# A change to a kernel

A Trainium2 kernel in Tile for eight cores. Each change is traced through the code before it is run; then its result is given, and at the end why.

## The inputs

From the reference program:

~~~python
kernel_name = 'mk_conv_attn_hybrid_d2_conv_nchw128_f0c822'
~~~

The reference program's inputs, by name, type and shape, before any split over the cores:

~~~text
x: bfloat16 [8, 128, 48, 48]
L0_conv_Wq: bfloat16 [128, 128]
L0_conv_bq: bfloat16 [128]
L0_conv_Wk: bfloat16 [128, 128]
L0_conv_bk: bfloat16 [128]
L0_conv_Wv: bfloat16 [128, 128]
L0_conv_bv: bfloat16 [128]
L0_conv_se_w1: bfloat16 [8, 128]
L0_conv_se_w2: bfloat16 [128, 8]
L0_conv_gamma: bfloat16 [1]
L1_ffn_router_w: bfloat16 [128, 8]
L1_ffn_router_b: bfloat16 [8]
L1_ffn_expert_w: bfloat16 [8, 128, 128]
L1_ffn_expert_b: bfloat16 [8, 128]
~~~

## The kernel

This version passes the check below. Parts that the changes do not touch are left out, as marked.

~~~python
from contextlib import ExitStack
from concourse import mybir, bass, masks
F32 = mybir.dt.float32
BF = mybir.dt.bfloat16
U32 = mybir.dt.uint32
ALU = mybir.AluOpType
ACT = mybir.ActivationFunctionType
N = 2304
C = 128
NB = N // 128
E = 8
L1_CHUNKS = [3] * 6
# ... lines 13 to 18 stand in the diff
    res, s = [], 0
    for n in sizes:
        res.append((s, n))
        s += n
    return res
def kernel(tc, ins, outs):
    nc = tc.nc
# ... lines 26 to 40 stand in the diff
            return tl
        x_sb = const.tile([C, N], BF, name="x_sb")
        xv = ins["x"].rearrange("b c h w -> (b c) (h w)")
# ... lines 44 to 48 left out
        blank = const.tile([C, 512], BF, name="blank")
        nc.vector.memset(blank[:], 0.0)
        def keep_warm(n, cols):
            wp = misc([C, 512])
# ... lines 53 to 56 left out
        bq = load("bq", [C, 1], ins["L0_conv_bq"][:].unsqueeze(1))
        wv = load("wv", [C, C], ins["L0_conv_Wv"][:, :])
        gam = load("gam", [C, 1], ins["L0_conv_gamma"][:].unsqueeze(0).to_broadcast([C, 1]))
        bv = load("bv", [C, 1], ins["L0_conv_bv"][:].unsqueeze(1))
        w1 = load("w1", [8, C], ins["L0_conv_se_w1"][:, :])
        w2 = load("w2", [C, 8], ins["L0_conv_se_w2"][:, :])
        rw = load("rw", [C, E], ins["L1_ffn_router_w"][:, :])
        rb = load("rb", [C, E], ins["L1_ffn_router_b"][:].unsqueeze(0).to_broadcast([C, E]))
        we = load("we", [C, E, C], ins["L1_ffn_expert_w"][:, :, :].rearrange("e d c -> d e c"))
# ... lines 66 to 72 stand in the diff
        nc.gpsimd.affine_select(out=g3, in_=g3, pattern=[[-4, 32], [0, 4]], compare_op=ALU.is_ge, fill=0.0,
                                base=0, channel_multiplier=1)
        nc.gpsimd.affine_select(out=g3, in_=g3, pattern=[[4, 32], [0, 4]], compare_op=ALU.is_ge, fill=0.0,
                                base=3, channel_multiplier=-1)
        gmat2 = const.tile([C, C], F32, name="gmat2")
        nc.gpsimd.tensor_scalar(gmat2[:], gmat[:], 1.0 / 1536.0, None, op0=ALU.mult)
# ... lines 79 to 83 left out
        ident = const.tile([C, C], BF, name="ident")
        masks.make_identity(nc, ident[:])
        identf = const.tile([C, C], F32, name="identf")
        nc.gpsimd.tensor_copy(identf[:], ident[:])
        iota8 = const.tile([C, E], U32, name="iota8")
# ... lines 89 to 93 left out
        stats = const.tile([C, 4, 6], F32, name="stats")
# ... lines 95 to 114 left out
        at = const.tile([C, C], BF, name="at")
# ... lines 116 to 118 left out
        ve = const.tile([C, 1], F32, name="ve")
        rstd = const.tile([C, 1], F32, name="rstd")
        xn = const.tile([C, N], BF, name="xn")
        def xn_chunk(k):
            sl = slice(k * 384, (k + 1) * 384)
            nc.vector.tensor_scalar(xn[:, sl], x_sb[:, sl], gst[:, 0:1], rstd[:, 0:1],
                                    op0=ALU.subtract, op1=ALU.mult)
        def fold_weights():
            nc.tensor.matmul(aps[:], lhsT=wq[:], rhs=wk[:], start=True, stop=True)
            nc.scalar.copy(at[:], aps[:])
            abps = misc([C, 1])
            nc.tensor.matmul(abps[:], lhsT=wk[:], rhs=bq[:], start=True, stop=True)
            nc.scalar.copy(ab[:], abps[:])
        def fold_values():
            wvps = misc([C, C], BF)
# ... lines 134 to 154 stand in the diff
        ym = const.tile([C, 1], F32, name="ym")
        h1 = const.tile([8, 1], F32, name="h1")
        yr = const.tile([C, 1], F32, name="yr")
# ... lines 158 to 160 left out
        def se_weights():
            w1ps = misc([C, 8], BF)
            nc.tensor.transpose(w1ps[:], w1[:], ident[0:8, 0:8])
            nc.vector.tensor_copy(w1t[:], w1ps[:])
            w2ps = misc([8, C], BF)
            nc.tensor.transpose(w2ps[:], w2[:], ident[:])
            nc.vector.tensor_copy(w2t[:], w2ps[:])
        def se_means():
            nc.gpsimd.tensor_add(ym[:], asum[:, 0, 0:1], asum[:, 1, 0:1])
            nc.gpsimd.tensor_scalar(ym[:], ym[:], 1.0 / 2304.0, gst[:, 0:1], op0=ALU.mult, op1=ALU.subtract)
# ... lines 171 to 185 stand in the diff
            nc.gpsimd.tensor_scalar(beta[:], yr[:], gst[:, 2:3], gbv[:, 0:1], op0=ALU.mult, op1=ALU.add)
        def xr_scale(k):
            sl = slice(k * 384, (k + 1) * 384)
            nc.gpsimd.tensor_scalar(xr[:, sl], x_sb[:, sl], alpha[:, 0:1], beta[:, 0:1], op0=ALU.mult, op1=ALU.add)
# ... lines 190 to 212 stand in the diff
        sT = const.tile([C, N], BF, name="sT")
        t2 = const.tile([C, NB, C], F32, name="t2")
        every = const.tile([C, 8, N], BF, name="every")
        rlall = const.tile([C, NB], F32, name="rlall")
        varall = const.tile([C, NB], F32, name="varall")
        nc.gpsimd.memset(gTs[:], 0.0)
        ones = const.tile([C, 1], BF, name="ones")
# ... lines 220 to 256 stand in the diff
            nc.sync.dma_start(out=out.rearrange("r c h w -> c r (h w)")[:, :, sl], in_=every[:, :, sl])
        def guard_count():
            ok = const.tile([C, NB], F32, name="ok")
            okb = const.tile([C, NB], BF, name="okb")
# ... lines 261 to 268 stand in the diff
            inc = cc.remote_dma_broadcast_einops(seen[:].unsqueeze(2), mine[:], remote_sem=recv,
                                                 repeat="R p f -> S p R f")
            cc.wait_inc(recv, inc, acquire=[seen[:]])
        def guard_flag():
# ... lines 273 to 275 left out
            nc.vector.tensor_scalar(bad[:], tot[:], 8.0 * N - 0.5, None, op0=ALU.is_lt)
            state["bad"] = bad
        def recompute():
# ... lines 279 to 285 stand in the diff
                neg = small.tile([C, 1], F32, name="neg", tag="neg")
                nc.vector.reduce_max(neg[:], row[:], axis=mybir.AxisListType.X)
                nc.vector.tensor_scalar_mul(neg[:], neg[:], -1.0)
                nc.scalar.activation(prow[:], row[:], ACT.Exp, bias=neg[:, 0:1])
                av = ps_av.tile([C, MAXB, 129], F32, name="av", tag="av")
                for k in range(6):
                    tp = misc([C, 384], BF)
                    for b in range(3):
                        j = k * 3 + b
                        nc.tensor.transpose(tp[:, b * 128:(b + 1) * 128], prow[:, j * 128:(j + 1) * 128], ident[:])
                    pt = ppool.tile([C, 512], BF, name="p", tag="p")
                    nc.vector.tensor_copy(pt[:, 0:384], tp[:])
                    for b in range(3):
                        j = k * 3 + b
                        nc.tensor.matmul(av[:, 0, :], lhsT=pt[:, b * 128:(b + 1) * 128], rhs=vals[:, j, 0:129],
                                         start=(j == 0), stop=(j == NB - 1))
                rl = small.tile([C, MAXB], F32, name="rl", tag="rl")
# ... lines 303 to 309 stand in the diff
                nc.tensor.transpose(tp[:, 0:128], dst, ident[:])
                nc.vector.tensor_copy(dst_t, tp[:, 0:128])
            tb = const.tile([C, 1, C], F32, name="tb")
            sb = const.tile([C, C], BF, name="sb")
            with tc.For_i(0, NB) as ib:
                av, rl = attend(ib, g, xn, v)
                nc.vector.scalar_tensor_tensor(tb[:, 0, :], av[:, 0, 0:128], rl[:, 0:1],
                                               xrt[:, bass.ds(ib, 1), :].rearrange("p a c -> p (a c)"),
                                               op0=ALU.mult, op1=ALU.add)
                nc.vector.tensor_copy(t[:, bass.ds(ib, 1), :], tb[:])
                normed_transpose(tb, sb[:], sT[:, bass.ds(ib * 128, 128)])
                nc.vector.tensor_copy(s[:, bass.ds(ib, 1), 0:128], sb[:].unsqueeze(1))
            with tc.For_i(0, NB) as ib:
                av, rl = attend(ib, sT, sT, s)
                nc.vector.scalar_tensor_tensor(tb[:, 0, :], av[:, 0, 0:128], rl[:, 0:1],
                                               t[:, bass.ds(ib, 1), :].rearrange("p a c -> p (a c)"),
                                               op0=ALU.mult, op1=ALU.add)
# ... lines 327 to 333 stand in the diff
                nc.scalar.copy(gT[0:E, 0:128], gtp[:, 0:128])
                yw = ywpool.tile([C, E, C], BF, name="yw", tag="yw")
# ... lines 336 to 342 stand in the diff
                for e in range(E):
                    nc.tensor.matmul(op[:, 0, :], lhsT=yw[:, e, :], rhs=ident[:], start=False, stop=(e == E - 1))
# ... lines 345 to 415 stand in the diff
            else:
# ... lines 417 to 508 stand in the diff
        def accumulate(i):
            layer, k, b0, nb, js = steps[i]
            if js[0] == 0:
                avs[layer, k] = ps_av.tile([C, MAXB, 129], F32, name="av", tag="av")
            av = avs[layer, k]
            p = ptiles.pop(i)
            vals = v if layer == 1 else s
            for n, j in enumerate(js):
                for b in range(nb):
# ... lines 518 to 529 stand in the diff
            nc.vector.tensor_copy(gst[:], gps[:])
            nc.gpsimd.tensor_tensor(rstd[:], ve[:], mhalf[:, 0:1], op=ALU.pow)
            se_means()
            fold_weights()
            fold_values()
# ... lines 535 to 584 stand in the diff
~~~

## The check

Each version is built for the chip and then run in the instruction-level simulator with its race detector on. The run must end, and the outputs must be finite and agree with the reference within bounds. A version can fail by a data race, a semaphore race, a deadlock, NaN or inf, wrong values, a read of memory that it has not written, or a refusal by the build. The simulator fills memory that was never written with NaN and refuses most reads of bytes that still belong to an earlier tile. Tile gives a tile its slot at its first write; tiles of one tag take their slots in the order in which the code first writes them, while other ready work may be reordered; a deadlock over slots is found when the kernel is built.

## Change 1, to the kernel above

~~~diff
--- before.py
+++ after.py
@@ -13,6 +13,7 @@
 L2_CHUNKS = [3, 3, 3, 2, 2, 2, 2, 1]
 MAXB = 3
 LOOKAHEAD = 2
+POOL_SUMS = 13
 def input_shard_spec():
     return {"x": (("core_a", "core_b", "hbm"), None, None, None)}
 def spans(sizes):
@@ -26,15 +27,17 @@
     out = outs[0]
     with ExitStack() as st:
         const = st.enter_context(tc.sbuf_pool(name="const", bufs=1))
-        small = st.enter_context(tc.sbuf_pool(name="small", bufs=4))
-        work = st.enter_context(tc.sbuf_pool(name="work", bufs=5))
-        ywpool = st.enter_context(tc.sbuf_pool(name="yw", bufs=10))
+        small = st.enter_context(tc.sbuf_pool(name="small", bufs=16))
+        work = st.enter_context(tc.sbuf_pool(name="work", bufs=9))
+        ywpool = st.enter_context(tc.sbuf_pool(name="yw", bufs=NB))
         ppool = st.enter_context(tc.sbuf_pool(name="pp", bufs=8))
-        ps_s = st.enter_context(tc.psum_pool(name="ps_s", bufs=3))
         ps_av = st.enter_context(tc.psum_pool(name="ps_av", bufs=2))
-        ps_m = st.enter_context(tc.psum_pool(name="ps_m", bufs=3))
-        def misc(shape, dt=F32):
-            return ps_m.tile(shape, dt, name="misc", tag="misc")
+        banks = [st.enter_context(tc.psum_pool(name=f"bank{n}", bufs=1)) for n in range(6)]
+        turn = [0]
+        def misc(shape, dt=F32, bank=None):
+            if bank is None:
+                bank = turn[0] = (turn[0] + 1) % len(banks)
+            return banks[bank].tile(shape, dt, name="misc", tag="misc")
         def load(name, shape, src, eng=None, dt=BF):
             tl = const.tile(shape, dt, name=name)
             (eng or nc.sync).dma_start(out=tl[:], in_=src)
@@ -66,7 +69,7 @@
         eb = const.tile([C, C], BF, name="eb")
         nc.gpsimd.memset(eb[:], 0.0)
         nc.sync.dma_start(out=eb[0:E, :], in_=ins["L1_ffn_expert_b"][:, :])
-        gTs = const.tile([C, 5, 384], BF, name="gTs")
+        gTs = const.tile([C, len(L2_CHUNKS), 384], BF, name="gTs")
         gmat = const.tile([C, C], F32, name="gmat")
         nc.gpsimd.memset(gmat[:], 1.0 / 6.0)
         g3 = gmat[:].rearrange("p (q r) -> p q r", r=4)
@@ -134,21 +137,26 @@
             nc.tensor.transpose(wvps[:], wv[:], ident[:])
             nc.vector.tensor_scalar_mul(wvt[:], wvps[:], gam[:, 0:1])
         g = const.tile([C, N], BF, name="g")
-        def g_chunk(k):
+        def g_chunk(k, bank=None):
             sl = slice(k * 384, (k + 1) * 384)
-            gp = misc([C, 384])
+            gp = misc([C, 384], bank=bank)
             nc.tensor.matmul(gp[:], lhsT=at[:], rhs=xn[:, sl], start=True, stop=True)
+            return gp
+        def g_store(k, gp):
+            sl = slice(k * 384, (k + 1) * 384)
             if k == 0:
                 nc.scalar.activation(g[:, sl], gp[:], ACT.Identity, bias=ab[:, 0:1])
             else:
                 nc.vector.tensor_scalar_add(g[:, sl], gp[:], ab[:, 0:1])
-        def v_chunk(k):
-            vp = misc([C, 3, C])
+        def v_chunk(k, bank=None):
+            vp = misc([C, 3, C], bank=bank)
             for b in range(3):
                 j = k * 3 + b
                 nc.tensor.matmul(vp[:, b, :], lhsT=xn[:, j * 128:(j + 1) * 128], rhs=wvt[:], start=True, stop=True)
+            return vp
+        def v_store(k, vp):
             nc.vector.tensor_copy(v[:, k * 3:(k + 1) * 3, 0:128], vp[:])
-        xr = const.tile([C, N], F32, name="xr")
+        xr = const.tile([C, N], BF, name="xr")
         xrt = const.tile([C, NB, C], F32, name="xrt")
         w1t = const.tile([C, 8], F32, name="w1t")
         w2t = const.tile([8, C], F32, name="w2t")
@@ -171,15 +179,20 @@
             nc.gpsimd.tensor_scalar(yr[:], mv[:, 0:1], 2.0 / 3.0, ym[:, 0:1], op0=ALU.mult, op1=ALU.add)
             nc.gpsimd.tensor_mul(ym[:], yr[:], rstd[:])
             nc.gpsimd.tensor_mul(gbv[:], gam[:], bv[:])
-        def se_hidden():
-            h1p = misc([8, 1])
+        ysig = const.tile([C, 1], F32, name="ysig")
+        def se_hidden(bank):
+            h1p = misc([8, 1], bank=bank)
             nc.tensor.matmul(h1p[:], lhsT=w1t[:], rhs=ym[:], start=True, stop=True)
+            return h1p
+        def se_relu(h1p):
             nc.vector.tensor_scalar_max(h1[:], h1p[:], 0.0)
-        def se_gate():
-            h2p = misc([C, 1])
+        def se_gate(bank):
+            h2p = misc([C, 1], bank=bank)
             nc.tensor.matmul(h2p[:], lhsT=w2t[:], rhs=h1[:], start=True, stop=True)
-            ysig = const.tile([C, 1], F32, name="ysig")
+            return h2p
+        def se_tanh(h2p):
             nc.scalar.activation(ysig[:], h2p[:], ACT.Tanh, scale=0.5)
+        def se_affine():
             nc.gpsimd.tensor_scalar(ysig[:], ysig[:], 0.5, 0.5, op0=ALU.mult, op1=ALU.add)
             nc.gpsimd.tensor_mul(yr[:], ysig[:], rstd[:])
             nc.gpsimd.tensor_scalar(alpha[:], yr[:], 1.0, None, op0=ALU.add)
@@ -190,23 +203,26 @@
         def halve_experts():
             nc.gpsimd.tensor_scalar(we[:], we[:], 0.5, None, op0=ALU.mult)
             nc.gpsimd.tensor_scalar(eb[0:E, :], eb[0:E, :], 0.5, None, op0=ALU.mult)
-        def xr_chunk(k):
-            xp = misc([C, 3, C])
+        def xr_chunk(k, bank):
+            xp = misc([C, 3, C], BF, bank=bank)
             for b in range(3):
                 j = k * 3 + b
-                nc.tensor.transpose(xp[:, b, :], xr[:, j * 128:(j + 1) * 128], identf[:])
+                nc.tensor.transpose(xp[:, b, :], xr[:, j * 128:(j + 1) * 128], ident[:])
+            return xp
+        def xr_store(k, xp):
             nc.vector.tensor_copy(xrt[:, k * 3:(k + 1) * 3, :], xp[:])
         def row_stats(src, b0, nb):
             mvb = small.tile([C, MAXB, 2], F32, name="mvb", tag="mvb")
             s6 = small.tile([C, MAXB, 6], F32, name="s6", tag="s6")
-            for b in range(nb):
+            ve_ = small.tile([C, MAXB], F32, name="ve_", tag="ve_")
+            rs = small.tile([C, MAXB], F32, name="rs", tag="rs")
+            def sums(b=0):
                 nc.vector.bn_stats(s6[:, b, :], src[:, b0 + b, :])
-            for b in range(nb):
+            def moments(b=0):
                 nc.vector.bn_aggr(mvb[:, b, :], s6[:, b, :])
-            ve_ = small.tile([C, MAXB], F32, name="ve_", tag="ve_")
-            nc.vector.tensor_scalar_add(ve_[:, 0:nb], mvb[:, 0:nb, 1], 1e-5)
-            rs = small.tile([C, MAXB], F32, name="rs", tag="rs")
-            return mvb, ve_, rs
+            def eps():
+                nc.vector.tensor_scalar_add(ve_[:, 0:nb], mvb[:, 0:nb, 1], 1e-5)
+            return mvb, ve_, rs, [sums, moments, eps]
         def row_rstd(ve_, rs, nb):
             nc.gpsimd.tensor_tensor(rs[:, 0:nb], ve_[:, 0:nb], mhalf[:, 0:nb], op=ALU.pow)
         t = const.tile([C, NB, C], F32, name="t")
@@ -220,37 +236,55 @@
         nc.gpsimd.memset(ones[:], 1.0)
         seen = const.tile([1, 8], F32, name="seen")
         mine = const.tile([1, 1], F32, name="mine")
-        def pick_experts(hT, nb):
-            lp = misc([C, MAXB, E])
-            for b in range(nb):
-                nc.tensor.matmul(lp[:, b, :], lhsT=hT[:, b * 128:(b + 1) * 128], rhs=rw[:], start=True, stop=True)
-            lg = small.tile([C, MAXB, E], F32, name="lg", tag="lg")
-            nc.vector.tensor_add(lg[:, 0:nb], lp[:, 0:nb], rb[:].unsqueeze(1).to_broadcast([C, nb, E]))
-            top = small.tile([C, MAXB, 8], F32, name="top", tag="top")
-            idx = small.tile([C, MAXB, 8], U32, name="idx", tag="idx")
-            for b in range(nb):
-                nc.vector.max(top[:, b, :], lg[:, b, :])
-            dd = small.tile([C, MAXB], F32, name="dd", tag="dd")
-            nc.vector.tensor_sub(dd[:, 0:nb], top[:, 0:nb, 0], top[:, 0:nb, 1])
-            th = small.tile([C, 2 * MAXB], F32, name="th", tag="th")
-            nc.scalar.activation(th[:, 0:nb], dd[:, 0:nb], ACT.Tanh, scale=0.5)
-            nc.scalar.activation(th[:, nb:2 * nb], dd[:, 0:nb], ACT.Tanh, scale=-0.5)
-            for b in range(nb):
-                nc.vector.max_index(idx[:, b, :], top[:, b, :], lg[:, b, :])
-            eq = small.tile([C, 2 * MAXB, E], F32, name="eq", tag="eq")
-            nc.vector.tensor_tensor(eq[:, 0:2 * nb].rearrange("p (r b) e -> p r b e", r=2),
-                                    iota8[:].unsqueeze(1).unsqueeze(1).to_broadcast([C, 2, nb, E]),
-                                    idx[:, 0:nb, 0:2].rearrange("p b r -> p r b").unsqueeze(3).to_broadcast([C, 2, nb, E]),
-                                    op=ALU.is_equal)
-            return th, eq
-        def gate_values(th, eq, gates, nb):
-            eqv = eq[:, 0:2 * nb]
-            nc.vector.scalar_tensor_tensor(eqv, th[:, 0:2 * nb].unsqueeze(2).to_broadcast([C, 2 * nb, E]), 1.0, eqv,
-                                           op0=ALU.add, op1=ALU.mult)
-            g32 = small.tile([C, MAXB, E], F32, name="g32", tag="g32")
-            nc.vector.tensor_add(g32[:, 0:nb], eq[:, 0:nb], eq[:, nb:2 * nb])
-            nc.vector.tensor_copy(gates[:, 0:nb], g32[:, 0:nb])
-            return g32
+        class Router:
+            def __init__(self, hT, gates, nb):
+                self.hT, self.gates, self.nb = hT, gates, nb
+                self.lg = small.tile([C, MAXB, E], F32, name="lg", tag="lg")
+                self.top = small.tile([C, MAXB, 8], F32, name="top", tag="top")
+                self.dd = small.tile([C, MAXB], F32, name="dd", tag="dd")
+                self.th = small.tile([C, 2 * MAXB], F32, name="th", tag="th")
+                self.idx = small.tile([C, MAXB, 8], U32, name="idx", tag="idx")
+                self.eq = small.tile([C, 2 * MAXB, E], F32, name="eq", tag="eq")
+                self.g32 = small.tile([C, MAXB, E], F32, name="g32", tag="g32")
+            def logits(self, bank=None):
+                lp = misc([C, MAXB, E], bank=bank)
+                for b in range(self.nb):
+                    nc.tensor.matmul(lp[:, b, :], lhsT=self.hT[:, b * 128:(b + 1) * 128], rhs=rw[:],
+                                     start=True, stop=True)
+                return lp
+            def add_bias(self, lp):
+                nb = self.nb
+                nc.vector.tensor_add(self.lg[:, 0:nb], lp[:, 0:nb], rb[:].unsqueeze(1).to_broadcast([C, nb, E]))
+            def maxima(self):
+                for b in range(self.nb):
+                    nc.vector.max(self.top[:, b, :], self.lg[:, b, :])
+            def margin(self):
+                nb = self.nb
+                nc.vector.tensor_sub(self.dd[:, 0:nb], self.top[:, 0:nb, 0], self.top[:, 0:nb, 1])
+            def tanhs(self):
+                nb = self.nb
+                nc.scalar.activation(self.th[:, 0:nb], self.dd[:, 0:nb], ACT.Tanh, scale=0.5)
+                nc.scalar.activation(self.th[:, nb:2 * nb], self.dd[:, 0:nb], ACT.Tanh, scale=-0.5)
+            def indices(self):
+                for b in range(self.nb):
+                    nc.vector.max_index(self.idx[:, b, :], self.top[:, b, :], self.lg[:, b, :])
+            def places(self):
+                nb = self.nb
+                nc.vector.tensor_tensor(
+                    self.eq[:, 0:2 * nb].rearrange("p (r b) e -> p r b e", r=2),
+                    iota8[:].unsqueeze(1).unsqueeze(1).to_broadcast([C, 2, nb, E]),
+                    self.idx[:, 0:nb, 0:2].rearrange("p b r -> p r b").unsqueeze(3).to_broadcast([C, 2, nb, E]),
+                    op=ALU.is_equal)
+            def weigh(self):
+                nb = self.nb
+                eqv = self.eq[:, 0:2 * nb]
+                nc.vector.scalar_tensor_tensor(eqv, self.th[:, 0:2 * nb].unsqueeze(2).to_broadcast([C, 2 * nb, E]),
+                                               1.0, eqv, op0=ALU.add, op1=ALU.mult)
+            def combine(self):
+                nb = self.nb
+                nc.vector.tensor_add(self.g32[:, 0:nb], self.eq[:, 0:nb], self.eq[:, nb:2 * nb])
+            def rounded(self):
+                nc.vector.tensor_copy(self.gates[:, 0:self.nb], self.g32[:, 0:self.nb])
         def gather_to_out(cc, recv, part, sl):
             inc = cc.remote_dma_broadcast_einops(every[:, :, sl], part, remote_sem=recv, repeat="R p f -> S p R f")
             cc.wait_inc(recv, inc, acquire=[every[:, :, sl]])
@@ -261,8 +295,12 @@
             nc.vector.tensor_scalar(ok[:], rlall[:], 1e-25, None, op0=ALU.is_ge)
             nc.vector.scalar_tensor_tensor(ok[:], rlall[:], 1e25, ok[:], op0=ALU.is_le, op1=ALU.mult)
             nc.vector.scalar_tensor_tensor(okb[:], varall[:], 2e-5, ok[:], op0=ALU.is_ge, op1=ALU.mult)
-            fl = misc([1, NB])
-            nc.tensor.matmul(fl[:], lhsT=ones[:], rhs=okb[:], start=True, stop=True)
+            state["okb"] = okb
+        def guard_sum(bank):
+            fl = misc([1, NB], bank=bank)
+            nc.tensor.matmul(fl[:], lhsT=ones[:], rhs=state["okb"][:], start=True, stop=True)
+            return fl
+        def guard_mine(fl):
             nc.vector.reduce_sum(mine[:], fl[:], axis=mybir.AxisListType.X)
         def guard_share():
             recv = cc.sems[len(L2_CHUNKS)]
@@ -279,7 +317,7 @@
             def attend(ib, queries, keys, vals):
                 row, prow = xr, x_sb
                 for k in range(6):
-                    sp = ps_s.tile([C, 512], F32, name="sp", tag="sp")
+                    sp = misc([C, 512])
                     nc.tensor.matmul(sp[:, 0:384], lhsT=queries[:, bass.ds(ib * 128, 128)], rhs=keys[:, k * 384:(k + 1) * 384],
                                      start=True, stop=True)
                     nc.vector.tensor_copy(row[:, k * 384:(k + 1) * 384], sp[:, 0:384])
@@ -303,7 +341,9 @@
                 nc.vector.reciprocal(rl[:, 0:1], av[:, 0, 128:129])
                 return av, rl
             def normed_transpose(src, dst, dst_t):
-                mvb, ve_, rs = row_stats(src, 0, 1)
+                mvb, ve_, rs, parts = row_stats(src, 0, 1)
+                for part in parts:
+                    part()
                 row_rstd(ve_, rs, 1)
                 nc.vector.tensor_scalar(dst, src[:, 0, :], mvb[:, 0, 0:1], rs[:, 0:1], op0=ALU.subtract, op1=ALU.mult)
                 tp = misc([C, 384], BF)
@@ -327,7 +367,10 @@
                 hT = work.tile([C, 384], BF, name="hT", tag="hT")
                 normed_transpose(tb, sb[:], hT[:, 0:128])
                 gates = small.tile([C, MAXB, E], BF, name="gates", tag="gates")
-                g32 = gate_values(*pick_experts(hT, 1), gates, 1)
+                rt = Router(hT, gates, 1)
+                rt.add_bias(rt.logits())
+                for part in (rt.maxima, rt.margin, rt.tanhs, rt.indices, rt.places, rt.weigh, rt.combine, rt.rounded):
+                    part()
                 gtp = misc([E, 384], BF)
                 nc.tensor.transpose(gtp[:, 0:128], gates[:, 0, :], ident[:])
                 gT = gTs[:, 0, :]
@@ -336,7 +379,7 @@
                 zb = work.tile([C, MAXB, C], BF, name="z", tag="z")
                 nc.vector.tensor_copy(zb[:, 0, :], tb[:, 0, :])
                 for q in range(2):
-                    gated(yw, hT, g32, 0, q, False)
+                    weigh_experts(yw, experts(hT, 0, q), rt.g32, 0, q, "dve")
                 op = misc([C, MAXB, C])
                 nc.tensor.matmul(op[:, 0, :], lhsT=eb[:], rhs=gT[:, 0:128], start=True, stop=False)
                 nc.tensor.matmul(op[:, 0, :], lhsT=zb[:, 0, :], rhs=ident[:], start=False, stop=False)
@@ -345,71 +388,90 @@
                 nc.scalar.copy(g[:, bass.ds(ib * 128, 128)], op[:, 0, :])
             with tc.collective(replica_groups=[list(range(8))], shared_outs=[every[:]], sems=1) as cc2:
                 gather_to_out(cc2, cc2.sems[0], g[:], slice(0, N))
-        now = {"pe": 0, "dve": 0, "pool": 0, "act": 0}
-        items = []
-        drained = []
         state = {}
-        class item:
-            def __init__(self, f, after=(), base=0, pe=0, dve=0, pool=0, act=0):
-                self.f, self.after, self.base, self.out = f, after, base, None
-                self.cost = {"pe": pe, "dve": dve, "pool": pool, "act": act}
-                items.append(self)
-            def ready(self):
-                if any(dep.out is None for dep, _ in self.after):
-                    return float("inf")
-                at = max([self.base] + [dep.out + d for dep, d in self.after])
-                return max(at, now["dve"] - 500) if self.cost["pe"] and self.cost["dve"] else at
-            def emit(self):
-                items.remove(self)
-                at = self.ready()
-                for eng in ("pe", "dve", "pool", "act"):
-                    if self.cost[eng]:
-                        at = now[eng] = max(now[eng], at + (0 if eng == "pe" else 150)) + self.cost[eng]
-                self.out = at
-                self.f()
-        def fill(room):
-            while room > 0:
-                able = [(it.ready(), n, it) for n, it in enumerate(items)]
-                if not able or min(able)[0] > now["pe"]:
-                    return
-                it = min(able)[2]
-                it.emit()
-                room -= it.cost["pe"]
-        def normalise(k, b0, nb, av, rl, resid, res, dst, extra):
-            st = {}
-            def stats():
-                nc.vector.reciprocal(rl, av[:, 0:nb, 128])
-                for b in range(nb):
-                    nc.vector.scalar_tensor_tensor(res[:, b0 + b, :], av[:, b, 0:128], rl[:, b:b + 1],
-                                                   resid[:, b0 + b, :], op0=ALU.mult, op1=ALU.add)
-                st["mvb"], st["ve"], st["rs"] = row_stats(res, b0, nb)
+        ops = []
+        free = {"pe": 0, "dve": 200, "act": 0, "pool": 600}
+        bank_free = [0] * len(banks)
+        def hop(a, b):
+            if a == b:
+                return {"pe": 0, "dve": 130, "act": 170, "pool": 110}[a]
+            return 200 if a == "pe" else 165
+        class op:
+            def __init__(self, f, deps=(), base=0, bank=False, bulk=False, frees=None, step=None, lag=0, **cost):
+                self.f, self.base, self.bank, self.bulk, self.frees, self.step = f, base, bank, bulk, frees, step
+                self.deps = [d if isinstance(d, tuple) else (d, None) for d in deps] + ([(frees, None)] if frees else [])
+                self.cost, self.lag, self.out, self.slot, self.tail, self.value = cost, lag, None, None, 0, None
+                self.waiting = len(self.deps)
+                self.users = []
+                for d, _ in self.deps:
+                    d.users.append(self)
+                ops.append(self)
+            def ready(self, eng):
+                at = self.base
+                for d, lat in self.deps:
+                    at = max(at, d.out + (hop(d.eng, eng) if lat is None else lat))
+                if self.bank:
+                    at = max(at, min(f for f in bank_free if f is not None))
+                return at
+            def emit(self, eng, start):
+                if self.bank:
+                    slot = min((f, n) for n, f in enumerate(bank_free) if f is not None)[1]
+                    bank_free[slot] = None
+                    self.slot = slot
+                    self.value = self.f(slot)
+                elif self.frees:
+                    self.value = self.f(self.frees.value, eng)
+                else:
+                    self.value = self.f()
+                free[eng] = start + self.cost[eng]
+                self.eng, self.out = eng, free[eng] + self.lag
+                if self.frees:
+                    bank_free[self.frees.slot] = self.out + 165
+                for u in self.users:
+                    u.waiting -= 1
+        def normalise(last, b0, nb, av, rl, resid, res, dst, extra, before):
+            mvb, ve_, rs, (sums, moments, eps) = row_stats(res, b0, nb)
+            def recip():
+                nc.vector.reciprocal(rl, av()[:, 0:nb, 128])
+            def add(b):
+                nc.vector.scalar_tensor_tensor(res[:, b0 + b, :], av()[:, b, 0:128], rl[:, b:b + 1],
+                                               resid[:, b0 + b, :], op0=ALU.mult, op1=ALU.add)
             def power():
-                row_rstd(st["ve"], st["rs"], nb)
-                extra(st["mvb"])
-            def scale():
-                for b in range(nb):
-                    nc.vector.tensor_scalar(dst[:, b, 0:128], res[:, b0 + b, :], st["mvb"][:, b, 0:1],
-                                            st["rs"][:, b:b + 1], op0=ALU.subtract, op1=ALU.mult)
-            it = item(stats, base=now["pe"], dve=700 + 540 * nb)
-            it.emit()
-            it = item(power, [(it, -400)], pool=(505, 664, 824)[nb - 1])
-            return item(scale, [(it, -150)], dve=256 * nb)
-        def post1(k, b0, nb, av):
+                row_rstd(ve_, rs, nb)
+                extra(mvb)
+            def scale(b):
+                nc.vector.tensor_scalar(dst[:, b, 0:128], res[:, b0 + b, :], mvb[:, b, 0:1], rs[:, b:b + 1],
+                                        op0=ALU.subtract, op1=ALU.mult)
+            r = op(recip, [last], dve=75)
+            adds = [op((lambda b: lambda: add(b))(b), [r] + before, dve=263) for b in range(nb)]
+            agg = []
+            for b in range(nb):
+                q = op((lambda b: lambda: sums(b))(b), [adds[b]], dve=202)
+                agg.append(op((lambda b: lambda: moments(b))(b), [q], dve=75))
+            e = op(eps, agg, dve=70)
+            p = op(power, [e], pool=(505, 664, 824)[nb - 1])
+            return adds, [op((lambda b: lambda: scale(b))(b), [p], dve=256) for b in range(nb)]
+        def post1(last, k, b0, nb, av):
             def extra(mvb):
                 nc.gpsimd.tensor_copy(varall[:, b0:b0 + nb], mvb[:, 0:nb, 1])
-            def transposes():
-                tp = misc([C, 384], BF)
+            def transposes(bank):
+                tp = misc([C, 384], BF, bank=bank)
                 for b in range(nb):
                     nc.tensor.transpose(tp[:, b * 128:(b + 1) * 128], s[:, b0 + b, 0:128], ident[:])
+                return tp
+            def store(tp, eng):
                 nc.vector.tensor_copy(sT[:, b0 * 128:(b0 + nb) * 128], tp[:, 0:nb * 128])
-            it = normalise(k, b0, nb, av, rlall[:, b0:b0 + nb], xrt, t, s[:, b0:b0 + nb, :], extra)
-            item(transposes, [(it, 150 if b0 + nb < NB else -200)], pe=200, dve=265)
-        def gated(yw, hT, g32, b, q, on_act):
-            spare = drained and b % 2 == 0
-            yp = ps_s.tile([C, 4, C], F32, name="sp", tag="sp") if spare else misc([C, 4, C])
+            adds, sc = normalise(last, b0, nb, av, rlall[:, b0:b0 + nb], xrt, t, s[:, b0:b0 + nb, :], extra, [xrs[k]])
+            tr = op(transposes, sc, bank=True, pe=66 * nb)
+            sTs.append(op(store, frees=tr, dve=65 + 67 * nb))
+            return adds
+        def experts(hT, b, q, bank=None):
+            yp = misc([C, 4, C], bank=bank)
             nc.tensor.matmul(yp[:].rearrange("p e c -> p (e c)"), lhsT=hT[:, b * 128:(b + 1) * 128],
                              rhs=we[:, q * 4:(q + 1) * 4, :].rearrange("p e c -> p (e c)"), start=True, stop=True)
-            if on_act:
+            return yp
+        def weigh_experts(yw, yp, g32, b, q, eng):
+            if eng == "act":
                 for e in range(4):
                     nc.scalar.activation(yw[:, q * 4 + e, :], yp[:, e, :], ACT.Copy,
                                          scale=g32[:, b, q * 4 + e:q * 4 + e + 1])
@@ -417,92 +479,113 @@
                 nc.vector.tensor_tensor(yw[:, q * 4:(q + 1) * 4, :], yp[:],
                                         g32[:, b, q * 4:(q + 1) * 4].unsqueeze(2).to_broadcast([C, 4, C]),
                                         op=ALU.mult)
-        def post2(k, b0, nb, av):
+        def post2(last, k, b0, nb, av):
             W = nb * 128
-            tail = len(L2_CHUNKS) - 1 - k
-            on_pe = (nb - 1,) if tail >= 3 else (0, 1, 2)
             rl = small.tile([C, MAXB], F32, name="rl", tag="rl")
             hn = work.tile([C, MAXB, C], BF, name="hn", tag="hn")
             hT = work.tile([C, 384], BF, name="hT", tag="hT")
             gates = small.tile([C, MAXB, E], BF, name="gates", tag="gates")
-            gT = gTs[:, k % 5, :]
+            gT = gTs[:, k, :]
             oT = work.tile([C, 384], BF, name="oT", tag="oT")
             z = work.tile([C, MAXB, C], BF, name="z", tag="z")
             yws = [ywpool.tile([C, E, C], BF, name="yw", tag="yw") for _ in range(nb)]
-            st = {}
-            def copy_z(mvb):
-                for b in range(nb):
-                    if b in on_pe:
-                        nc.gpsimd.tensor_copy(z[:, b, :], t2[:, b0 + b, :])
-            def transposes():
-                hp = misc([C, 384], BF)
+            rt = Router(hT, gates, nb)
+            cp = 50 + 107 * nb
+            def transposes(bank):
+                hp = misc([C, 384], BF, bank=bank)
                 for b in range(nb):
                     nc.tensor.transpose(hp[:, b * 128:(b + 1) * 128], hn[:, b, :], ident[:])
+                return hp
+            def store_h(hp, eng):
                 nc.scalar.copy(hT[:, 0:W], hp[:, 0:W])
-            def router():
-                st["th"], st["eq"] = pick_experts(hT, nb)
-            def gate():
-                st["g32"] = gate_values(st["th"], st["eq"], gates, nb)
-            def gate_t():
-                gtp = misc([E, 384], BF)
+            def gate_t(bank):
+                gtp = misc([E, 384], BF, bank=bank)
                 for b in range(nb):
                     nc.tensor.transpose(gtp[:, b * 128:(b + 1) * 128], gates[:, b, :], ident[:])
+                return gtp
+            def store_g(gtp, eng):
                 nc.scalar.copy(gT[0:E, 0:W], gtp[:, 0:W])
-            def add_halves(b):
+            def halves(b):
                 yw = yws[b]
-                return lambda: nc.gpsimd.tensor_add(yw[:, 0:4], yw[:, 0:4], yw[:, 4:8])
-            def add_rest(b):
-                def f():
-                    yw = yws[b]
-                    nc.gpsimd.tensor_add(yw[:, 0:2], yw[:, 0:2], yw[:, 2:4])
-                    nc.gpsimd.tensor_add(yw[:, 0], yw[:, 0], yw[:, 1])
-                    nc.gpsimd.tensor_add(z[:, b, :], yw[:, 0], t2[:, b0 + b, :])
-                return f
-            def finish():
-                op = misc([C, MAXB, C])
-                mms = [(op[:, 0:nb, :].rearrange("p b c -> p (b c)"), eb[:], gT[:, 0:W])]
-                for b in range(nb):
-                    mms.append((op[:, b, :], z[:, b, :], ident[:]))
-                    if b in on_pe:
-                        mms += [(op[:, b, :], yws[b][:, e, :], ident[:]) for e in range(E)]
-                for n, (o, lhsT, rhs) in enumerate(mms):
-                    nc.tensor.matmul(o, lhsT=lhsT, rhs=rhs, start=(n == 0), stop=(n == len(mms) - 1))
-                nc.scalar.copy(oT[:, 0:W], op[:, 0:nb, :].rearrange("p b c -> p (b c)"))
+                nc.gpsimd.tensor_add(yw[:, 0:4], yw[:, 0:4], yw[:, 4:8])
+            def rest(b):
+                yw = yws[b]
+                nc.gpsimd.tensor_add(yw[:, 0:2], yw[:, 0:2], yw[:, 2:4])
+                nc.gpsimd.tensor_add(yw[:, 0], yw[:, 0], yw[:, 1])
+                nc.gpsimd.tensor_add(z[:, b, :], yw[:, 0], t2[:, b0 + b, :])
+            def copy_z(b):
+                nc.gpsimd.tensor_copy(z[:, b, :], t2[:, b0 + b, :])
+            def bias(bank):
+                o = misc([C, MAXB, C], bank=bank)
+                nc.tensor.matmul(o[:, 0:nb, :].rearrange("p b c -> p (b c)"), lhsT=eb[:], rhs=gT[:, 0:W],
+                                 start=True, stop=False)
+                return o
+            def total_(b):
+                o = first.value
+                mms = [z[:, b, :]]
+                if b0 + b >= POOL_SUMS:
+                    mms += [yws[b][:, e, :] for e in range(E)]
+                for n, lhsT in enumerate(mms):
+                    nc.tensor.matmul(o[:, b, :], lhsT=lhsT, rhs=ident[:], start=False,
+                                     stop=(b == nb - 1 and n == len(mms) - 1))
+            def store_o(o, eng):
+                nc.scalar.copy(oT[:, 0:W], o[:, 0:nb, :].rearrange("p b c -> p (b c)"))
             def send():
                 gather_to_out(cc, cc.sems[k], oT[:, 0:W], slice(b0 * 128, (b0 + nb) * 128))
-            it = normalise(k, b0, nb, av, rl[:, 0:nb], t, t2, hn, copy_z)
-            it = item(transposes, [(it, 150)], pe=66 * nb)
-            it = item(router, [(it, 800)], pe=20 * nb, dve=500 + 154 * nb)
-            it = item(gate, [(it, 150)], dve=600)
-            gt = item(gate_t, [(it, 150)], pe=66 * nb)
-            after = [(gt, 700)]
+            adds, sc = normalise(last, b0, nb, av, rl[:, 0:nb], t, t2, hn, lambda mvb: None, [])
+            tr = op(transposes, sc, bank=True, pe=66 * nb)
+            sh = op(store_h, frees=tr, act=cp)
+            lo = op(rt.logits, [sh], bank=True, pe=25 * nb)
+            ab_ = op(lambda lp, eng: rt.add_bias(lp), frees=lo, dve=85)
+            mx = op(rt.maxima, [ab_], dve=77 * nb)
+            mg = op(rt.margin, [mx], dve=71)
+            th = op(rt.tanhs, [mg], act=190)
+            ix = op(rt.indices, [mx], dve=77 * nb)
+            pl = op(rt.places, [ix], dve=102)
+            wg = op(rt.weigh, [pl, th], dve=102)
+            co = op(rt.combine, [wg], dve=85)
+            rd = op(rt.rounded, [co], dve=77)
+            gt = op(gate_t, [rd], bank=True, pe=66 * nb)
+            sg = op(store_g, frees=gt, act=cp)
+            done = []
             for b in range(nb):
+                evs = []
                 for q in range(2):
-                    on_act = tail <= 1 and q == 1
-                    y = item((lambda b, q, a: lambda: gated(yws[b], hT, st["g32"], b, q, a))(b, q, on_act),
-                             [(it, -300)], pe=262, dve=(0 if on_act else 610), act=(1010 if on_act else 0))
-                    after.append((y, 150))
-                if b not in on_pe:
-                    y = item(add_halves(b), [(y, 0)], pool=1150)
-                    after.append((item(add_rest(b), [(y, -100)], pool=1600), 100))
-            it = item(finish, after, pe=66 * nb * 2 + 528 * len([b for b in range(nb) if b in on_pe]))
-            item(send, [(it, 600)], pool=50)
+                    y = op((lambda b, q: lambda bank: experts(hT, b, q, bank))(b, q), [sh, (pl, 50)], bank=True,
+                           bulk=True, pe=263)
+                    evs.append(op((lambda b, q: lambda yp, eng: weigh_experts(yws[b], yp, rt.g32, b, q, eng))(b, q),
+                                  [co], frees=y, dve=602, act=1004))
+                if b0 + b < POOL_SUMS:
+                    h = op((lambda b: lambda: halves(b))(b), evs, pool=1105)
+                    done.append([op((lambda b: lambda: rest(b))(b), [h], pool=1605)])
+                else:
+                    done.append(evs + [op((lambda b: lambda: copy_z(b))(b), [adds[b]], pool=230)])
+            first = it = op(bias, [sg] + [(d, -100) for d in done[0]], bank=True, pe=66 * nb)
+            for b in range(nb):
+                it = op((lambda b: lambda: total_(b))(b), [it] + done[b], pe=66 if b0 + b < POOL_SUMS else 594)
+            so = op(store_o, [it], frees=first, act=cp)
+            op(send, [(so, 0)], pool=50)
+            return adds
         steps = []
         for layer, chunks in ((1, L1_CHUNKS), (2, L2_CHUNKS)):
             for k, (b0, nb) in enumerate(spans(chunks)):
                 per = (3, 2, 1)[nb - 1]
                 steps += [(layer, k, b0, nb, range(j, j + per)) for j in range(0, NB, per)]
+        total = len(steps)
         ptiles = {}
         avs = {}
-        def scores(i):
+        def scores(i, bank):
             layer, k, b0, nb, js = steps[i]
             W = nb * 128
             keys, queries = (xn, g) if layer == 1 else (sT, sT)
-            sp = ps_s.tile([C, 512], F32, name="sp", tag="sp")
+            sp = misc([C, 512], bank=bank)
             for n, j in enumerate(js):
                 nc.tensor.matmul(sp[:, n * W:(n + 1) * W], lhsT=keys[:, j * 128:(j + 1) * 128],
                                  rhs=queries[:, b0 * 128:b0 * 128 + W], start=True, stop=True)
-            W *= len(js)
+            return sp
+        def exps(i, sp):
+            layer, k, b0, nb, js = steps[i]
+            W = nb * 128 * len(js)
             p = ppool.tile([C, 512], BF, name="p", tag="p")
             nc.scalar.activation(p[:, 0:W], sp[:, 0:W], ACT.Exp, bias=(0.0 if layer == 1 else -128.0))
             ptiles[i] = p
@@ -518,12 +601,97 @@
                     q = n * nb + b
                     nc.tensor.matmul(av[:, b, :], lhsT=p[:, q * 128:(q + 1) * 128], rhs=vals[:, j, 0:129],
                                      start=(j == 0 and b == 0), stop=(j == NB - 1 and b == nb - 1))
-        def step_cost(i):
-            return 132 * steps[i][3] * len(steps[i][4])
-        total = len(steps)
+        sTs = []
+        def per_chunk(f, *args):
+            return lambda *more: f(*args, *more)
+        xns = [None] * 2 + [op(per_chunk(xn_chunk, k), dve=290) for k in range(2, 6)]
+        vs = [None]
+        for k in range(1, 6):
+            pv = op(per_chunk(v_chunk, k), [xns[k]] if xns[k] else [], base=250 + 1100 * (k - 1), bank=True, pe=200)
+            vs.append(op((lambda k: lambda vp, eng: v_store(k, vp))(k), frees=pv, dve=465))
+        o1 = op(se_hidden, base=900, bank=True, pe=25)
+        o1 = op(lambda h1p, eng: se_relu(h1p), frees=o1, dve=70)
+        o1 = op(se_gate, [o1], bank=True, pe=25)
+        o1 = op(lambda h2p, eng: se_tanh(h2p), frees=o1, act=200)
+        o1 = op(se_affine, [o1], pool=700)
+        xrs = []
+        gs = [None]
+        for k in range(6):
+            o1 = op(per_chunk(xr_scale, k), [o1], pool=640)
+            px = op(per_chunk(xr_chunk, k), [o1], base=5000 + 1500 * k, bank=True, pe=200)
+            xrs.append(op((lambda k: lambda xp, eng: xr_store(k, xp))(k), frees=px, dve=265))
+        for k in range(1, 6):
+            pg = op(per_chunk(g_chunk, k), [xns[k]] if xns[k] else [], base=5500 + 7200 * (k - 1), bank=True, pe=200)
+            gs.append(op((lambda k: lambda gp, eng: g_store(k, gp))(k), frees=pg, dve=525))
+        op(halve_experts, base=18000, pool=1800)
+        prev_s = prev_av = None
+        chunk_adds = []
+        for i in range(total):
+            layer, k, b0, nb, js = steps[i]
+            cost = 66 * nb * len(js)
+            if layer == 1:
+                need_s = [gs[k], xns[js[0] // 3]]
+                need_av = [vs[js[0] // 3]]
+            else:
+                need_s = [sTs[j // 3] for j in sorted({*js, *range(b0, b0 + nb)})]
+                need_av = []
+            if js[0] == 0 and len(chunk_adds) >= 2:
+                need_av += chunk_adds[-2]
+            prev_s = op(per_chunk(scores, i), [d for d in need_s + [prev_s] if d], bank=True, step=("s", i), pe=cost)
+            ex = op((lambda i: lambda sp, eng: exps(i, sp))(i), frees=prev_s, act=51 + 0.833 * 128 * nb * len(js))
+            prev_av = op(per_chunk(accumulate, i), [d for d in need_av + [prev_av, ex] if d], step=("av", i), pe=cost)
+            if js[-1] == NB - 1:
+                chunk_adds.append((post1 if layer == 1 else post2)(prev_av, k, b0, nb, per_chunk(avs.get, (layer, k))))
+                if (layer, k) == (1, len(L1_CHUNKS) - 1):
+                    gc = op(guard_count, sTs, dve=260)
+                    gc = op(guard_sum, [gc], bank=True, pe=25)
+                    gc = op(lambda fl, eng: guard_mine(fl), frees=gc, dve=70)
+                    gc = op(guard_share, [gc], pool=50, lag=8000)
+                    op(guard_flag, [gc], dve=200)
+        for o in reversed(ops):
+            o.tail = min(o.cost.values()) + max([0] + [u.tail + 160 for u in o.users])
+        pending = list(ops)
+        done_av = [0]
+        def rank(o, eng, r):
+            if eng == "pe":
+                if o.step and o.step[0] == "s":
+                    return (0 if o.step[1] - done_av[0] < LOOKAHEAD else 3, 0)
+                return (2, 0) if o.step else (1, -o.tail)
+            if eng == "act":
+                return (0, r)
+            return (0, -o.tail)
+        def choose():
+            best = None
+            held = sum(f is None for f in bank_free)
+            able = {e: [] for e in free}
+            for o in pending:
+                if o.waiting:
+                    continue
+                if o.bank and held >= len(banks) - (1 if o.bulk else 0):
+                    continue
+                if o.step and o.step[0] == "s" and o.step[1] - done_av[0] > LOOKAHEAD:
+                    continue
+                for eng in o.cost:
+                    if eng == "act" and len(o.cost) > 1 and done_av[0] < total - 2:
+                        continue
+                    r = o.ready(eng)
+                    able[eng].append((max(r, free[eng]), r, o))
+            for eng, lst in able.items():
+                if not lst:
+                    continue
+                least = min(x[0] for x in lst)
+                _, at, _, o = min((rank(o, eng, r), at, n, o) for n, (at, r, o) in enumerate(lst) if at <= least + 40)
+                alt = [max(o.ready(e), free[e]) + c for e, c in o.cost.items() if e != eng and
+                       not (e == "act" and done_av[0] < total - 2)]
+                if alt and min(alt) < at + o.cost[eng]:
+                    continue
+                if best is None or at < best[0]:
+                    best = (at, eng, o)
+            return best
         with (tc.collective(replica_groups=[list(range(8))], shared_outs=[every[:], seen[:]],
                             sems=len(L2_CHUNKS) + 1) as cc,
-              tc.manual_schedule(engines={mybir.EngineType.PE, mybir.EngineType.DVE, mybir.EngineType.Pool})):
+              tc.manual_schedule(engines={mybir.EngineType.PE, mybir.EngineType.DVE, mybir.EngineType.Pool,
+                                          mybir.EngineType.Activation})):
             keep_warm(12, 512)
             group_stats()
             nc.vector.tensor_scalar(ve[:], gps[:, 0:1], gps[:, 2:3], gps[:, 1:2], op0=ALU.mult, op1=ALU.add)
@@ -535,50 +703,23 @@
             se_weights()
             keep_warm(12, 128)
             xn_chunk(0)
-            g_chunk(0)
-            v_chunk(0)
+            g_store(0, g_chunk(0))
+            v_store(0, v_chunk(0))
             keep_warm(6, 128)
             xn_chunk(1)
-            scores(0)
-            scores(1)
-            xn_chunk(2)
-            for k in range(3, 6):
-                item((lambda k: lambda: xn_chunk(k))(k), base=100 + 800 * (k - 3), dve=290)
-            for n, k in enumerate(range(1, 6)):
-                item((lambda k: lambda: v_chunk(k))(k), base=250 + 1100 * n, pe=200, dve=465)
-            se = item(se_hidden, base=900, pe=20, dve=70)
-            se = item(se_gate, [(se, 150)], pe=20, pool=900)
-            for k in range(6):
-                se = item((lambda k: lambda: xr_scale(k))(k), [(se, -100)], pool=640)
-                item((lambda k: lambda: xr_chunk(k))(k), [(se, 100)], base=5000 + 1000 * k, pe=400, dve=465)
-            for k in range(1, 6):
-                item((lambda k: lambda: g_chunk(k))(k), base=6200 + 7000 * (k - 1), pe=200, dve=525)
-            item(halve_experts, base=18000, pool=1800)
-            for i in range(total):
-                if i + LOOKAHEAD < total:
-                    scores(i + LOOKAHEAD)
-                layer, k, b0, nb, js = steps[i]
-                fill(330)
-                accumulate(i)
-                now["pe"] += step_cost(i)
-                now["act"] = max(now["act"], now["pe"] - 800)
-                if js[-1] == NB - 1:
-                    av = avs.pop((layer, k))
-                    if layer == 1:
-                        post1(k, b0, nb, av)
-                        if k == len(L1_CHUNKS) - 1:
-                            gc = item(guard_count, base=now["pe"] + 5600, pe=20, dve=400)
-                            gs = item(guard_share, [(gc, 300)], pool=50)
-                            item(guard_flag, [(gs, 8000)], dve=200)
-                    else:
-                        post2(k, b0, nb, av)
-            drained.append(True)
-            wp = ps_s.tile([C, 512], F32, name="sp", tag="sp")
-            while items:
-                it = min((it.ready(), n, it) for n, it in enumerate(items))[2]
-                while it.cost["pe"] and now["pe"] + 66 < it.ready():
-                    nc.tensor.matmul(wp[:, 0:128], lhsT=blank[:, 0:128], rhs=blank[:, 0:128], start=True, stop=True)
-                    now["pe"] += 66
-                it.emit()
+            wp = None
+            while pending:
+                start, eng, o = choose()
+                if eng == "pe" and done_av[0] == total and start > free["pe"] + 400:
+                    spare = [n for n, f in enumerate(bank_free) if f is not None and f <= free["pe"]]
+                    if spare:
+                        wp = misc([C, 512], bank=spare[0])
+                        for _ in range(int((start - free["pe"] - 200) // 66)):
+                            nc.tensor.matmul(wp[:, 0:128], lhsT=blank[:, 0:128], rhs=blank[:, 0:128], start=True,
+                                             stop=True)
+                pending.remove(o)
+                o.emit(eng, start)
+                if o.step and o.step[0] == "av":
+                    done_av[0] += 1
         with tc.If(nc.values_load(state["bad"][:], min_val=0, max_val=1) != 0, preferred_fallthrough_block=False):
             recompute()
~~~

### Trace

**1. Hunks in order.**
- `POOL_SUMS = 13` is new.
- `small` 4→16, `work` 5→9, `yw` 10→18. `ps_s` and `ps_m` give way to six one-slot PSUM pools `bank0..5`, and `misc` rotates over them or takes `bank=`.
- `gTs` grows to 8 rows.
- `g_chunk`, `v_chunk`, the squeeze gate and `xr_chunk` split into producer and reader. `xr` becomes BF, and its transposes use `ident` and BF PSUM.
- `row_stats` returns callables, and `Router` replaces `pick_experts`/`gate_values`.
- `guard_count` splits in three.
- `recompute` follows the new helpers.
- `item`/`fill` becomes `op` plus `choose`. `post1`, `post2`, `scores` and `exps` become ops.
- The main loop emits ops in the chosen order, and `manual_schedule` gains Activation.

**2. PSUM space.** `av` is [128,3,129] F32, 1548 bytes, so one bank in each of 2 slots. Six banks plus two make 8. The largest misc tile is [C,512] or [C,4,C] F32, exactly 2048 bytes. The eight banks are filled and not exceeded.

**3. SBUF space.** Growth: yw 8×2048 = 16384; work 4×(4×768) = 12288; small 12×about 960 = 11520; gTs 2304; less 4608 for `xr`.
Printed large tiles:
- `every` 36864; `t`, `t2`, `xrt` 27648
- five [C,N] BF 23040; `we` 2048; `v` and `s` about 9400; `gTs` 6144
- yw 36864; work 27648; pp 8192; small about 15400
- remaining constants about 7000

The sum is near 200 KB against about 208 KiB usable (the Trainium skill's SBUF page). About 12 KB is spare, though unprinted constants are not counted.

**4. Could a bank receive a new tile before the old tile's reader is written in the code?** `emit` sets `bank_free[slot] = None` for a `bank=True` op. Only the matching `frees` op restores it, after its function has been called. `choose` refuses a bank op when `held >= len(banks)`. For `scores(0)`: slot 0, freed by `exps(0)`. `scores(1)` and `scores(2)` take other free slots. So each reader precedes the next writer of that bank, and no slot cycle arises there. Before the loop, `misc()` rotates: `abps`, `wvps`, `w1ps`, `w2ps`, and the first g and v tiles are each read right after being written. `gps` is read before `fold_weights`. Where `gps` and `aps` are allocated is left out.

**5. The long-held bank.** `bias` opens a bank that only `store_o` frees, and the `total_` ops between wait for `done[b]`, which needs `experts` banks. Could bias holders starve experts? Experts are `bulk`, so they need `held` below 5. Scores hold at most three, because of the `LOOKAHEAD` test, and each is freed by `exps`. Router and transpose banks are freed by ops that need no bank. Starvation would need five chunks with bias open and later experts unissued. Bias waits for `done[0]`, which follows two expert evacuations and a pool chain of about 2.7 µs, while experts of b=1,2 become ready at the same moment as those of b=0. Five at once is not plausible.

**6. Could `choose` return None otherwise?** The `alt` test may skip a dual-engine op on DVE because ACT ends earlier, while ACT picks another op that prefers DVE. With o1 chosen by DVE and o2 by ACT, this needs o2's DVE start strictly below o1's yet within the 40 ns window, with everything else idle or also skipped. It is a narrow coincidence; the printed costs do not force it.

**7. `av` slots.** A chunk's first accumulate adds `chunk_adds[-2]`. For chunk 2 the list holds chunks 0 and 1, so it waits for chunk 0's adds, which follow `recip`. All reads of the old `av` precede the slot's reuse; chunk 13 waits on 11 likewise.

**8. Is every reader emitted after its writer?** `waiting` must reach zero, so only missing edges matter.
- Layer 1 scores at k=3, j=10 need `gs[3]` and `xns[3]`; accumulate needs `vs[3]`. The `None` entries match `xn_chunk(0)`, `xn_chunk(1)`, `g_store(0,...)` and `v_store(0,...)`, emitted before the loop.
- `add` in `post1` waits for `xrs[k]`, covering blocks 3k to 3k+2.
- Layer 2 scores need `sTs[j // 3]` for keys and queries; `s` and `t` precede those through `tr`, `sc`, `adds`.
- `guard_count` waits for all `sTs`, and `varall` is written in `power`, an ancestor. `state["okb"]` is set before `guard_sum`.

**9. `halve_experts` has no dependents.** `experts` reads `we` and `bias` reads `eb`. Could they be emitted first? Its base is 18000 on Pool. Layer 1 alone costs PE 108 steps × 2 × 198 ≈ 42.8 µs, and Pool then has only short `power` ops and six `xr_scale`. Its start becomes least on an idle Pool near 18 µs, well before any layer 2 expert.

**10. Sum paths.** The first L2 spans total 3+3+3+2+2 = 13, so `POOL_SUMS` falls on a chunk boundary. Below it `rest` writes `z` from `yw` and `t2`; above it `copy_z` writes `z` and PE adds eight `yw` slices. `bias` uses `start=True` once over 0:nb, then every matmul has `start=False`. The PSUM page says `first_mm` clears the whole bank's bits, but no other tile shares that bank. The last stop falls at b == nb-1.

**11. Tag counts.** `mvb`, `s6`, `ve_`, `rs` have 14 tiles in 16 slots; `hn`, `hT`, `oT`, `z` have 8 in 9; `yw` has 18 in 18. `p` is held by at most three steps of 8. Creating them early does no harm, as slots go at first write.

**12. Operands.** `xr` BF with `ident` BF into BF PSUM keeps the transpose dtype; DVE then copies to F32. `weigh_experts` on ACT scales by a [C,1] column, and Pool never touches PSUM. `row = xr` in BF affects only `recompute`. Rounding the residual to BF costs about 2^-9 relative, like the other BF operands.

**13. Collectives.** Each chunk keeps `cc.sems[k]` and its own `every` slice, and the guard keeps sem 8. Order is the same on all cores, so `guard_flag` waits only for peers' earlier work. The warm-up `wp` uses a bank with a numeric free time, so its readers are already written.

**14. Weighing.** No fault follows from the printed lines. Residual risks are `choose` returning None, a left-out use of `ps_s` or `ps_m`, and SBUF left uncounted. The riskiest access is a new tile in a one-slot bank, closed by `bank_free[self.frees.slot] = self.out + 165`. The forecast is a pass.

Verdict before the run: it passes the check (chance of passing: 75 in 100).

### Result

The version passed the check.

## Why change 1 passed

A near version read memory that it had not written, or went out of bounds:

~~~text
concourse.bass_interp.WorkerFailure: Worker process crashed during simulation: 1 (exit code 1), 2 (exit code 1), 3 (exit code 1), 4 (exit code 1), 5 (exit code 1), 6 (exit code 1), 7 (exit code 1), 8 (exit code 1)
Worker 1 raised RuntimeError: Attempt to read data for sbuf tensor varall_235 (id: 59) accessed memory that's partially uninitialized
(The other workers' errors are in this exception's `raised`, and on stderr.)
~~~

From that version to this one:

~~~diff
--- before.py
+++ after.py
@@ -644,6 +644,6 @@
                 chunk_adds.append((post1 if layer == 1 else post2)(prev_av, k, b0, nb, per_chunk(avs.get, (layer, k))))
                 if (layer, k) == (1, len(L1_CHUNKS) - 1):
-                    gc = op(guard_count, chunk_adds[-1], base=0, dve=260)
-                    gc = op(guard_sum, [sTs[-1], gc], bank=True, pe=25)
+                    gc = op(guard_count, sTs, dve=260)
+                    gc = op(guard_sum, [gc], bank=True, pe=25)
                     gc = op(lambda fl, eng: guard_mine(fl), frees=gc, dve=70)
                     gc = op(guard_share, [gc], pool=50, lag=8000)
~~~

`guard_count` reads all 18 columns of `rlall` and `varall`, so both must be fully written when it is emitted. `rlall` is filled by `recip`, before the adds. `varall` is filled later, by `nc.gpsimd.tensor_copy(varall[:, b0:b0 + nb], mvb[:, 0:nb, 1])`, which `extra` runs inside `power`. That is after the adds, `sums`, `moments` and `eps`.

In this code only its `deps` keep `guard_count` from being emitted before another op (`choose` otherwise goes by modelled times and rank), and a dependency exists only on a write already emitted. The line that keeps it right is `gc = op(guard_count, sTs, dve=260)`. Each entry of `sTs` is a `store` that follows `transposes`, then `scale`, then `power`. `post1` for the last chunk runs just before, so `sTs` holds all six chunks.

The near version gave `chunk_adds[-1]` instead: the adds of the last layer 1 chunk, which are ancestors of `power`. `guard_count` could be emitted before that `power`. The near run's message names exactly this buffer: `varall_235` was "partially uninitialized". Likely the missing columns are the last chunk's three, 15 to 17; the message does not name them. The later wait on `sTs[-1]` stood only on `guard_sum`, after the read. The deciding rule comes from the code and the message.

On a chip. No chip run of this version is shown, and a pass in the simulator leaves that open.

The trace in hindsight. The forecast was right. Step 8 decided it: "`varall` is written in `power`, an ancestor" is the edge that the near version lacked.

False steps:
- Step 5, "a pool chain of about 2.7 µs": true only for blocks below 13. The last three layer 2 chunks have none, and there `done[0]` is `evs` plus `copy_z`.
- Step 9, "Pool then has only short `power` ops and six `xr_scale`": `se_affine` (pool=700) is there too.
- Step 11 left out `recompute`: "14 tiles" is 16; "have 8 in 9" is 9 for `hT` and `z`; "18 in 18" is 19 `yw` tiles.

The pass settles the doubts of step 14: `choose` returning None, left-out uses of `ps_s` or `ps_m`, and SBUF space. Steps 3 and 4 rested partly on left-out allocations.

To carry over. When a hand-made scheduler orders ops by listed dependencies, check for each op that its list reaches the writer of every buffer it reads; an early stage of the same chunk does not cover a buffer that a later stage of it fills.
